# Reordered hand-over from the last layer's final chunks to the tile-by-tile output projection and layernorm, on the scalar, tensor and vector engines

A Trainium2 kernel in raw Bass, reviewed for correctness before it was run.

## The reference

~~~python
import numpy as np
import jax
import jax.numpy as jnp
def _softmax(x, axis=-1):
    return jax.nn.softmax(x, axis=axis)
def _gelu(x):
    return jax.nn.gelu(x, approximate=True)
def _silu(x):
    return jax.nn.silu(x)
def _sigmoid(x):
    return jax.nn.sigmoid(x)
def _layernorm(x, axis=-1, eps=1e-05):
    m = jnp.mean(x, axis=axis, keepdims=True)
    v = jnp.var(x, axis=axis, keepdims=True)
    return (x - m) / jnp.sqrt(v + eps)
def _scatter_add(tgt, idx, src, axis=0):
    return tgt.at[idx].add(src)
def _segment_sum(src, seg, n):
    return jax.ops.segment_sum(src, seg, n)
kernel_name = 'mk_seq_postln_d1_jaxref_r8_d09523'
def setup_inputs(seed: int=0):
    np.random.seed(seed)
    _w = jnp.asarray
    def _L0_attn_setup():
        import jax, jax.numpy as jnp
        import numpy as np
        DEPTH, DIM, DFF, VOCAB = (4, 64, 256, 512)
        EPS = 1e-05
        def layernorm(x, w, b):
            mu = jnp.mean(x, axis=-1, keepdims=True)
            var = jnp.mean((x - mu) ** 2, axis=-1, keepdims=True)
            return (x - mu) * jax.lax.rsqrt(var + EPS) * w + b
        def sconv(x, phazor_c, last_conv_c):
            B, L, D = x.shape
            r = jnp.abs(phazor_c)
            p = jnp.tanh(r) * jnp.exp(1j * jnp.angle(phazor_c))
            prog = p[None, :] ** jnp.arange(L, dtype=jnp.float32)[:, None]
            filt_fft = jnp.fft.fft(prog, n=2 * L, axis=0)
            x_fft = jnp.fft.fft(x.astype(jnp.complex64), n=2 * L, axis=1)
            conv = jnp.fft.ifft(filt_fft[None] * x_fft, axis=1)[:, :L]
            conv = conv + last_conv_c[None, None, :] * prog[None] * p[None, None, :]
            return conv.real.astype(x.dtype)
        def _forward(x, Win, bin, ln1_w, ln1_b, phz_re, phz_im, lc_re, lc_im, sc_lin, ln2_w, ln2_b, W1, b1, W2, b2, lnl_w, lnl_b, Wout, bout):
            h = jnp.einsum('blv,dv->bld', x, Win) + bin
            def body(h, p):
                l1w, l1b, pr, pi, lr, li, scl, l2w, l2b, w1, b1_, w2, b2_ = p
                y = jax.nn.silu(layernorm(h, l1w, l1b))
                y = sconv(y, pr + 1j * pi, lr + 1j * li)
                h = h + y * scl
                y = layernorm(h, l2w, l2b)
                y = jax.nn.silu(jnp.einsum('bld,fd->blf', y, w1) + b1_)
                y = jnp.einsum('blf,df->bld', y, w2) + b2_
                return (h + y, None)
            xs = (ln1_w, ln1_b, phz_re, phz_im, lc_re, lc_im, sc_lin, ln2_w, ln2_b, W1, b1, W2, b2)
            h, _ = jax.lax.scan(body, h, xs)
            h = layernorm(h, lnl_w, lnl_b)
            return jnp.einsum('bld,vd->blv', h, Wout) + bout
        key = jax.random.key(seed)
        ks = jax.random.split(key, 20)
        f32 = jnp.float32
        inp = {}
        inp['x'] = jax.random.normal(ks[0], (2, 512, VOCAB), dtype=f32)
        inp['Win'] = jax.random.normal(ks[1], (DIM, VOCAB), dtype=f32) * VOCAB ** (-0.5)
        inp['bin'] = jnp.zeros((DIM,), f32)
        inp['ln1_w'] = jnp.ones((DEPTH, DIM), f32)
        inp['ln1_b'] = jnp.zeros((DEPTH, DIM), f32)
        ang = 2 * np.pi * jnp.arange(DIM, dtype=f32) / DIM
        mag = jnp.abs(jax.random.normal(ks[2], (DEPTH, DIM), dtype=f32))
        inp['phz_re'] = mag * jnp.cos(ang)[None]
        inp['phz_im'] = mag * jnp.sin(ang)[None]
        inp['lc_re'] = jax.random.normal(ks[3], (DEPTH, DIM), dtype=f32)
        inp['lc_im'] = jax.random.normal(ks[4], (DEPTH, DIM), dtype=f32)
        inp['sc_lin'] = jnp.ones((DEPTH, DIM), f32)
        inp['ln2_w'] = jnp.ones((DEPTH, DIM), f32)
        inp['ln2_b'] = jnp.zeros((DEPTH, DIM), f32)
        inp['W1'] = jax.random.normal(ks[5], (DEPTH, DFF, DIM), dtype=f32) * DIM ** (-0.5)
        inp['b1'] = jnp.zeros((DEPTH, DFF), f32)
        inp['W2'] = jax.random.normal(ks[6], (DEPTH, DIM, DFF), dtype=f32) * DFF ** (-0.5)
        inp['b2'] = jnp.zeros((DEPTH, DIM), f32)
        inp['lnl_w'] = jnp.ones((DIM,), f32)
        inp['lnl_b'] = jnp.zeros((DIM,), f32)
        inp['Wout'] = jax.random.normal(ks[7], (VOCAB, DIM), dtype=f32) * DIM ** (-0.5)
        inp['bout'] = jnp.zeros((VOCAB,), f32)
        return inp
    _L0_attn_in = _L0_attn_setup()
    def _L0_ffn_setup():
        import jax, jax.numpy as jnp
        import numpy as np
        H = 512
        I = 1376
        CS = 8
        CB = 8192
        def _dequant(codebook, idx):
            return codebook[idx].reshape(idx.shape[0], -1)
        key = jax.random.key(seed)
        k0, k1, k2, k3, k4 = jax.random.split(key, 5)
        x = jax.random.normal(k0, (4, 256, H), dtype=jnp.float32)
        codebook = jax.random.normal(k1, (CB, CS), dtype=jnp.float32)
        idx_gate = jax.random.randint(k2, (I, H // CS), 0, CB, dtype=jnp.int32)
        idx_up = jax.random.randint(k3, (I, H // CS), 0, CB, dtype=jnp.int32)
        idx_down = jax.random.randint(k4, (H, I // CS), 0, CB, dtype=jnp.int32)
        return {'x': x, 'codebook': codebook, 'idx_gate': idx_gate, 'idx_up': idx_up, 'idx_down': idx_down}
    _L0_ffn_in = _L0_ffn_setup()
    _d = {'L0_attn_x': _L0_attn_in['x'], 'L0_attn_Win': _L0_attn_in['Win'], 'L0_attn_bin': _L0_attn_in['bin'], 'L0_attn_ln1_w': _L0_attn_in['ln1_w'], 'L0_attn_ln1_b': _L0_attn_in['ln1_b'], 'L0_attn_phz_re': _L0_attn_in['phz_re'], 'L0_attn_phz_im': _L0_attn_in['phz_im'], 'L0_attn_lc_re': _L0_attn_in['lc_re'], 'L0_attn_lc_im': _L0_attn_in['lc_im'], 'L0_attn_sc_lin': _L0_attn_in['sc_lin'], 'L0_attn_ln2_w': _L0_attn_in['ln2_w'], 'L0_attn_ln2_b': _L0_attn_in['ln2_b'], 'L0_attn_W1': _L0_attn_in['W1'], 'L0_attn_b1': _L0_attn_in['b1'], 'L0_attn_W2': _L0_attn_in['W2'], 'L0_attn_b2': _L0_attn_in['b2'], 'L0_attn_lnl_w': _L0_attn_in['lnl_w'], 'L0_attn_lnl_b': _L0_attn_in['lnl_b'], 'L0_attn_Wout': _L0_attn_in['Wout'], 'L0_attn_bout': _L0_attn_in['bout'], 'L0_ffn_codebook': _L0_ffn_in['codebook'], 'L0_ffn_idx_gate': _L0_ffn_in['idx_gate'], 'L0_ffn_idx_up': _L0_ffn_in['idx_up'], 'L0_ffn_idx_down': _L0_ffn_in['idx_down']}
    _x0 = _d['L0_attn_x']
    _d['L0_attn_x'] = jax.random.normal(jax.random.fold_in(jax.random.key(seed), 1), (1, 2048, 512), dtype=_x0.dtype)
    del _x0
    return _d
def reference(L0_attn_x, L0_attn_Win, L0_attn_bin, L0_attn_ln1_w, L0_attn_ln1_b, L0_attn_phz_re, L0_attn_phz_im, L0_attn_lc_re, L0_attn_lc_im, L0_attn_sc_lin, L0_attn_ln2_w, L0_attn_ln2_b, L0_attn_W1, L0_attn_b1, L0_attn_W2, L0_attn_b2, L0_attn_lnl_w, L0_attn_lnl_b, L0_attn_Wout, L0_attn_bout, L0_ffn_codebook, L0_ffn_idx_gate, L0_ffn_idx_up, L0_ffn_idx_down):
    def _L0_attn_ref(x, Win, bin, ln1_w, ln1_b, phz_re, phz_im, lc_re, lc_im, sc_lin, ln2_w, ln2_b, W1, b1, W2, b2, lnl_w, lnl_b, Wout, bout):
        import jax, jax.numpy as jnp
        import numpy as np
        DEPTH, DIM, DFF, VOCAB = (4, 64, 256, 512)
        EPS = 1e-05
        def layernorm(x, w, b):
            mu = jnp.mean(x, axis=-1, keepdims=True)
            var = jnp.mean((x - mu) ** 2, axis=-1, keepdims=True)
            return (x - mu) * jax.lax.rsqrt(var + EPS) * w + b
        def sconv(x, phazor_c, last_conv_c):
            B, L, D = x.shape
            r = jnp.abs(phazor_c)
            p = jnp.tanh(r) * jnp.exp(1j * jnp.angle(phazor_c))
            prog = p[None, :] ** jnp.arange(L, dtype=jnp.float32)[:, None]
            filt_fft = jnp.fft.fft(prog, n=2 * L, axis=0)
            x_fft = jnp.fft.fft(x.astype(jnp.complex64), n=2 * L, axis=1)
            conv = jnp.fft.ifft(filt_fft[None] * x_fft, axis=1)[:, :L]
            conv = conv + last_conv_c[None, None, :] * prog[None] * p[None, None, :]
            return conv.real.astype(x.dtype)
        def _forward(x, Win, bin, ln1_w, ln1_b, phz_re, phz_im, lc_re, lc_im, sc_lin, ln2_w, ln2_b, W1, b1, W2, b2, lnl_w, lnl_b, Wout, bout):
            h = jnp.einsum('blv,dv->bld', x, Win) + bin
            def body(h, p):
                l1w, l1b, pr, pi, lr, li, scl, l2w, l2b, w1, b1_, w2, b2_ = p
                y = jax.nn.silu(layernorm(h, l1w, l1b))
                y = sconv(y, pr + 1j * pi, lr + 1j * li)
                h = h + y * scl
                y = layernorm(h, l2w, l2b)
                y = jax.nn.silu(jnp.einsum('bld,fd->blf', y, w1) + b1_)
                y = jnp.einsum('blf,df->bld', y, w2) + b2_
                return (h + y, None)
            xs = (ln1_w, ln1_b, phz_re, phz_im, lc_re, lc_im, sc_lin, ln2_w, ln2_b, W1, b1, W2, b2)
            h, _ = jax.lax.scan(body, h, xs)
            h = layernorm(h, lnl_w, lnl_b)
            return jnp.einsum('bld,vd->blv', h, Wout) + bout
        return _forward(x, Win, bin, ln1_w, ln1_b, phz_re, phz_im, lc_re, lc_im, sc_lin, ln2_w, ln2_b, W1, b1, W2, b2, lnl_w, lnl_b, Wout, bout)
    def _L0_ffn_ref(x, codebook, idx_gate, idx_up, idx_down):
        import jax, jax.numpy as jnp
        import numpy as np
        H = 512
        I = 1376
        CS = 8
        CB = 8192
        def _dequant(codebook, idx):
            return codebook[idx].reshape(idx.shape[0], -1)
        Wg = _dequant(codebook, idx_gate)
        Wu = _dequant(codebook, idx_up)
        Wd = _dequant(codebook, idx_down)
        g = jnp.einsum('bsh,ih->bsi', x, Wg)
        u = jnp.einsum('bsh,ih->bsi', x, Wu)
        h = jax.nn.silu(g) * u
        return jnp.einsum('bsi,hi->bsh', h, Wd)
    x = L0_attn_x
    x = _layernorm(x + _L0_attn_ref(x, L0_attn_Win, L0_attn_bin, L0_attn_ln1_w, L0_attn_ln1_b, L0_attn_phz_re, L0_attn_phz_im, L0_attn_lc_re, L0_attn_lc_im, L0_attn_sc_lin, L0_attn_ln2_w, L0_attn_ln2_b, L0_attn_W1, L0_attn_b1, L0_attn_W2, L0_attn_b2, L0_attn_lnl_w, L0_attn_lnl_b, L0_attn_Wout, L0_attn_bout), axis=-1)
    x = _layernorm(x + _L0_ffn_ref(x, L0_ffn_codebook, L0_ffn_idx_gate, L0_ffn_idx_up, L0_ffn_idx_down), axis=-1)
    return x
_drawn_inputs = setup_inputs
def setup_inputs(seed=0):
    import zlib
    import numpy as np
    out = dict(_drawn_inputs(seed))
    spreads = {'L0_attn_bin': (0.0, 0.1),
     'L0_attn_ln1_w': (1.0, 0.2),
     'L0_attn_ln1_b': (0.0, 0.1),
     'L0_attn_sc_lin': (1.0, 0.2),
     'L0_attn_ln2_w': (1.0, 0.2),
     'L0_attn_ln2_b': (0.0, 0.1),
     'L0_attn_b1': (0.0, 0.1),
     'L0_attn_b2': (0.0, 0.1),
     'L0_attn_lnl_w': (1.0, 0.2),
     'L0_attn_lnl_b': (0.0, 0.1),
     'L0_attn_bout': (0.0, 0.1)}
    factors = {'L0_attn_lc_re': 6.355, 'L0_attn_lc_im': 4.905}
    for name, (base, spread) in spreads.items():
        noise = np.random.default_rng([zlib.crc32(name.encode()), seed]).standard_normal(out[name].shape)
        drawn = base * np.exp(spread * noise) if base else spread * noise
        out[name] = jnp.asarray(drawn.astype(out[name].dtype))
    for name, factor in factors.items():
        out[name] = (out[name] * factor).astype(out[name].dtype)
    return out
~~~

## The kernel before

This version passed the check below.

Parts that the change does not touch are left out, as marked.

~~~python
from contextlib import ExitStack
import numpy as np
import concourse.bass as bass
from concourse import mybir
F32 = mybir.dt.float32
F32R = mybir.dt.float32r
I32 = mybir.dt.int32
U16 = mybir.dt.uint16
ALU = mybir.AluOpType
ACT = mybir.ActivationFunctionType
P = 128
EPS = 1e-5
TINY = 1e-30
LN1_W, LN1_B, SC_LIN, LN2_W, LN2_B, B2, PHZ_RE, PHZ_IM, LC_RE, LC_IM, B1 = range(11)
PER_LAYER = 12
COS_C, SIN_C, DECAY, STATE0, B1P, B2C = 12, 13, 14, 15, 16, 18
LAYER_COLS = 19
def build(nc, a, out):
    L, D = a["L0_attn_ln1_w"].shape
    T, V = a["L0_attn_x"].shape[1:]
    FF = a["L0_attn_W1"].shape[1]
    CB, CS = a["L0_ffn_codebook"].shape
    INNER = a["L0_ffn_idx_gate"].shape[0]
    C = 512
    NC = T // C
    NT = T // P
    TPC = C // P
    KT = V // P
    FK = FF // P
    FULL = INNER // P
    REST = INNER - FULL * P
    TILES = FULL + 1
    JG = V // CS
    JD = P // CS
    JP = 2 * JG
    QUADS = JP // 4
    UNIT = QUADS // 2
    TURNS, PARTS = 4, 4
    BOTH = (0, 5)
    POOLED = sorted([2 * k + 1 for k in range(FULL)] + [2 * k for k in BOTH])
    UP_AFTER = (0, 0, 4, 7, 13, 17, 20, 24, 25, 26, 30, 33)
    def place_of(unit):
        return unit // 2 if unit % 2 else FULL + BOTH.index(unit // 2)
    def turns_of(unit):
        return range(1, TURNS) if unit in POOLED else range(TURNS)
    ORDER = [(unit, turn, part) for unit in range(2 * TILES) for turn in turns_of(unit) for part in range(PARTS)]
    ALL_QUADS = len(ORDER)
    LOW = 512
    LT = LOW // P
    HIGH = CB // LOW
    NL = L * PER_LAYER
    LNL_W, LNL_B, BIN, ROWS = NL, NL + 1, NL + 2, NL + 3
    ITEMS = L * NC
    WRING = 4
    BCS = 5
    RING = 3
    UPS = 2
    LEAD = 4
    IRING = RING + 1
    SUB = 32
    CHOSEN = 5
    EARLY = 8
    AHEAD_QUADS = sum(unit < 2 for unit, _, _ in ORDER) + LEAD
    ODD_SHARES = 5
    FIRST_SHARES = 9
    AHEAD_STEPS = range(9, 17)
    TURN_DOWN = (4, 3)
    TURN_LAST = 20
    REFILL = 12
    FIRST_DOWN = 13
    def shares_of(k):
        return FIRST_SHARES if k == 0 else ODD_SHARES if k % 2 and k < FULL - 1 else len(quads_of(k)) // NC
    def chunk_at(k, slot):
        c, share = divmod(slot, shares_of(k))
        return c + (1 if k == 0 else 0), share
    def last_of(k):
        return NC + 1 if k % 2 and k < FULL - 1 else NC
    def turn_slot(k):
        return TURN_LAST if k == FULL - 1 else TURN_DOWN[k % 2]
    def quads_in(t):
        slots = AHEAD_QUADS - EARLY
        return range(EARLY + -(-t * slots // ITEMS), EARLY + -(-(t + 1) * slots // ITEMS))
    def cand_of(quad):
        return quad % 3 if quad < AHEAD_QUADS else (quad - AHEAD_QUADS) % 3
    def cand_freed_by(quad):
        return max((q for q in range(quad) if cand_of(q) == cand_of(quad)), default=-1)
    def quads_of(k):
        first, last = (min(ALL_QUADS, sum(unit < 2 * n + 2 for unit, _, _ in ORDER) + LEAD) for n in (k, k + 1))
        return range(first, last)
    def unit_of(quad):
# ... lines 91 to 99 left out
    def rows_in(unit):
        return P if unit // 2 < FULL else REST
    def width(quad):
        return rows_in(unit_of(quad))
# ... lines 104 to 108 left out
    parts = nc.dram_tensor("index_parts", (FULL, QUADS, 2, 4, P), U16).ap()
    parts_rest = nc.dram_tensor("index_parts_rest", (QUADS, 2, 4, REST), U16).ap()
    with ctx:
        def sb(name, shape, dt=F32, where=ctx):
            return where.enter_context(nc.sbuf_tensor(name, shape, dt))
        def sem(name):
            return ctx.enter_context(nc.semaphore(name))
        bank = [ctx.enter_context(nc.psum_tensor(f"bank{i}", [P, 512], F32)) for i in range(5)]
        cand = [ctx.enter_context(nc.psum_tensor(f"cand{i}", [P, 512], F32)) for i in range(3)]
# ... lines 118 to 122 left out
        idx_down = sb("idx_down", [P, KT, IRING * JD], I32)
        mv = sb("mv", [P, NT, 2])
        rstd = sb("rstd", [P, NT])
        shift = sb("shift", [P, NT])
        eps = sb("eps", [P, 1])
# ... lines 128 to 196 left out
        def act_of(k):
            return (act_hi[:, k % 2, :], act_lo[:, k % 2, :]) if k < FULL else act_rest
        def wd_of(k):
            return wd[k % 2] if k < FULL else wd_rest
        sem_names = """consts_made masks_made iotas_made eps_made means_made centre_made
            first_index_in index_in index_down_in index_up_kept idx_cleared first_split idx_split rows_in x_in0 x_in1 x_in2 x_in3 w_in bout_in book_in
            parts_turned parts_kept parts_out0 parts_out1 parts_out2 turned_x x_kept turned_w w_kept rows_turned cols_made sums_made b1_made bout_sum bout_made
            h_sum h_begun phase_sqrt phase_tanh q_made mag_made link layer_made book_made
            sq1_made var1 rs1_made normed1 silu_made turned_back scanned damped rotated state_kept mixed h_mid
            sq2_made var2 rs2_made normed2 spread ff_made ff_back h_made hn_made
            attn_out x_added stats_made aggregated rstd_made shift_made x1_made x1_turned x1_hi x1_lo
            bc_in0 bc_in1 bc_in2 bc_in3 bc_in4 one_hot_made candidates chosen_made summed picked_hi picked_lo
            up_in0 up_in1 down_in0 down_in1 down_in2 turned_down w_hi w_lo gate_made up_made gate_silu product act_hi_made act_lo_made
            down_made down_added out_normed stored""".split()
        s = {n: sem(n) for n in sem_names}
        ROW_DMAS = 10 + FK + 3
        block = ctx.enter_context(nc.Block())
        @block.sync
        def _(sp):
# ... lines 216 to 218 left out
            def spread_parts(quad):
# ... lines 220 to 223 left out
                if quad >= BCS:
                    sp.wait_ge(s["chosen_made"], quad - BCS + 1)
                whole = parts[n] if n < FULL else parts_rest
                src = whole[slot:slot + 1].rearrange("o m j p -> o (m j p)").to_broadcast([P, 8 * nw])
                sp.dma_start(bc[quad % BCS][:, 0:8 * nw], src).then_inc(s[f"bc_in{quad % BCS}"], 16)
            def parts_out(k):
                sp.wait_ge(s["parts_kept"], k + 1)
                whole, nw = (parts[k], P) if k < FULL else (parts_rest, REST)
                for m in range(2):
                    sp.dma_start(whole[:, m, :, :], parts_t[k % 3][:, m, 0:nw]).then_inc(s[f"parts_out{k % 3}"], 16)
            def refill(k):
                columns = JD if k < FULL else REST // CS
                done = k - IRING
                sp.wait_ge(s[f"down_in{done % RING}"], 16 * KT * JD * (done // RING + 1))
# ... lines 238 to 282 left out
        def _(pool):
# ... lines 284 to 305 left out
            def gather_up(n):
                pool.wait_ge(s["index_up_kept"], 2 if POOLED[n] >= 2 else 1)
                if n >= UPS:
                    pool.wait_ge(s["summed"], rounds_through(POOLED[n - UPS]))
# ... lines 310 to 314 left out
            def gather_down(k, q):
                if q == 0:
                    pool.wait_ge(s["index_down_in"], 16 * (1 + max(0, k - IRING + 1)))
                    if k >= RING:
                        pool.wait_ge(s["turned_down"], k - RING + 1)
                for j in range(JD if k < FULL else REST // CS):
                    column = k % IRING * JD + j
                    pool.indirect_dma_start(stage_down[k % RING][:, q, j * CS:(j + 1) * CS], None, a["L0_ffn_codebook"],
# ... lines 323 to 331 left out
        def _(act):
# ... lines 333 to 340 left out
            for c in range(1, NC):
                load_x(c)
            def root(dst, src):
                return act.activation(dst, src, ACT.Abs_reciprocal_sqrt, bias=eps[0:dst.shape[0], :])
            def keep_parts(k, src):
# ... lines 346 to 370 left out
            def square1(i):
                if i < NC:
                    act.wait_ge(s["h_begun"], i + 1)
                else:
                    act.wait_ge(s["h_made"], i - NC + 1)
                if i:
# ... lines 377 to 409 left out
            def normalize(t, shifted, signal):
                act.wait_ge(s["shift_made"], shifted)
                act.activation(x[:, t, :], x[:, t, :], ACT.Identity, bias=shift[:, t:t + 1], scale=rstd[:, t:t + 1]).then_inc(s[signal], 1)
            def keep_x1(t):
                act.wait_ge(s["x1_turned"], t + 1)
                act.activation(x1t_hi[t // TPC][:, :, (t % TPC) * P:(t % TPC + 1) * P],
                               turned_x1[t % 2][:, :].rearrange("p (k n) -> p k n", k=KT), ACT.Copy).then_inc(s["x1_hi"], 1)
            def square2(i):
                c = i % NC
                act.wait_ge(s["h_mid"], i + 1)
                if i >= 2:
                    act.wait_ge(s["var2"], i - 1)
                act.activation(sq2[i % 2], h[:, c * C:(c + 1) * C], ACT.Square).then_inc(s["sq2_made"], 1)
            def root1(i):
                act.wait_ge(s["var1"], i + 1)
                if i:
                    act.wait_ge(s["normed1"], min(i, ITEMS))
                if i > ITEMS:
                    act.wait_ge(s["hn_made"], i - ITEMS)
                root(rs1, bank[1][:, :]).then_inc(s["rs1_made"], 1)
            def root2(i):
                act.wait_ge(s["var2"], i + 1)
                if i:
                    act.wait_ge(s["normed2"], i)
                root(rs2, bank[2][:, :]).then_inc(s["rs2_made"], 1)
            def silus(i):
                lay = cols[:, i // NC, :]
                act.wait_ge(s["spread"], i + 1)
                if i:
                    act.wait_ge(s["ff_back"], i)
                for k in range(FK):
                    done = act.activation(ff[:, k, :], bank[1 + k][:, :], ACT.Silu, bias=lay[:, B1P + k:B1P + k + 1])
                done.then_inc(s["ff_made"], 1)
            kept = 0
            for t in range(ITEMS):
                root1(t)
                if t >= 2:
                    root2(t - 2)
                lay = cols[:, t // NC, :]
                act.wait_ge(s["normed1"], t + 1)
                if t:
                    act.wait_ge(s["scanned"], t)
                act.activation(y, xn, ACT.Silu, bias=lay[:, LN1_B:LN1_B + 1], scale=lay[:, LN1_W:LN1_W + 1]).then_inc(s["silu_made"], 1)
                if t >= 2:
                    silus(t - 2)
                if t:
                    square2(t - 1)
                square1(t + 1)
                act.preload_act_table(ACT.Abs_reciprocal_sqrt)
                while kept < unit_of(quads_in(t)[0]):
                    keep_picked(kept)
                    kept += 1
            root1(ITEMS)
            root2(ITEMS - 2)
            square2(ITEMS - 1)
            silus(ITEMS - 2)
            square1(ITEMS + 1)
            root1(ITEMS + 1)
            root2(ITEMS - 1)
            for n in range(NT + 2):
                if n == 2:
                    silus(ITEMS - 1)
                    square1(ITEMS + 2)
                if n == 4:
                    root1(ITEMS + 2)
                if n == 5:
                    square1(ITEMS + 3)
                if n == 7:
                    root1(ITEMS + 3)
                if n >= 2:
                    keep_x1(n - 2)
                if 1 <= n <= NT:
                    normalize(n - 1, n, "x1_made")
                if n < NT:
                    act.wait_ge(s["aggregated"], n + 1)
                    root(rstd[:, n:n + 1], mv[:, n, 1:2]).then_inc(s["rstd_made"], 1)
            def down_hi(k, n):
                act.wait_ge(s["turned_down"], k + 1)
                act.activation(wd_of(k)[0:n, 0, :], bank[2][0:n, :], ACT.Copy).then_inc(s["w_hi"], 1)
            def silu(k, n, c):
                done = NC * k + c
                act.wait_ge(s["gate_made"], done + 1)
                if done >= 2:
                    act.wait_ge(s["act_lo_made"], done - 1)
                act.activation(prod[0:n, c % 2, :], bank[0][0:n, :], ACT.Silu).then_inc(s["gate_silu"], 1)
            silu(0, P, 0)
            def product_hi(k, n, c):
                act.wait_ge(s["product"], NC * k + c + 1)
                act.activation(act_of(k)[0][0:n, c * C:(c + 1) * C], prod[0:n, c % 2, :], ACT.Copy).then_inc(s["act_hi_made"], 1)
            for k in range(FULL):
                shares = shares_of(k)
                quads = quads_of(k)
                for slot, quad in enumerate(quads):
                    c, share = chunk_at(k, slot)
                    if c < NC and share == shares // 2:
                        silu(k, P, c)
                    if 1 <= c < last_of(k) and share == 1:
                        product_hi(k, P, c - 1)
                    if slot == turn_slot(k):
                        down_hi(k, P)
                    if ends_unit(quad - 2):
                        keep_picked(unit_of(quad - 2))
                if k % 2 == 0:
                    product_hi(k, P, NC - 1)
            keep_picked(2 * TILES - 1)
            product_hi(FULL - 1, P, NC - 1)
            def out_roots(tiles, n, measured):
                act.wait_ge(s["aggregated"], NT + measured)
                tiles = slice(tiles, tiles + n)
                root(rstd[:, tiles], mv[:, tiles, 1:2].rearrange("p t o -> p (t o)")).then_inc(s["rstd_made"], 1)
            def out_chunk(c):
                out_roots(c * TPC, TPC, (c + 1) * TPC)
                for t in range(c * TPC, (c + 1) * TPC):
                    normalize(t, NT + c + 1, "out_normed")
            for c in range(NC):
                silu(FULL, REST, c)
                product_hi(FULL, REST, c)
                if c == 0:
                    down_hi(FULL, REST)
                if c >= 2:
                    out_chunk(c - 2)
            out_chunk(NC - 2)
            for n in range(TPC):
                t = (NC - 1) * TPC + n
                out_roots(t, 1, t + 1)
                normalize(t, NT + NC + n, "out_normed")
        @block.tensor
        def _(pe):
# ... lines 538 to 558 left out
            def candidates(quad):
# ... lines 560 to 563 left out
                if quad == AHEAD_QUADS:
                    pe.wait_ge(s["x_added"], NT - 1)
                elif quad == AHEAD_QUADS + 1:
                    pe.wait_ge(s["x1_lo"], NT - 1)
                elif quad == AHEAD_QUADS + 2:
                    pe.wait_ge(s["x1_lo"], NT)
                for m in range(2):
# ... lines 571 to 673 left out
            turn_x(15, bank[1])
            h_in(3, bank[2])
            candidates(3)
            add_up(2)
            pe.wait_ge(s["idx_split"], 1)
            pe.wait_ge(s["x_kept"], 15)
            turn_parts(1, bank[0])
            pe.wait_ge(s["x_kept"], 16)
            turn_parts(2, bank[1])
            pe.wait_ge(s["h_begun"], 4)
            turn_parts(3, bank[2])
            candidates(4)
            add_up(3)
            for k in range(4, TILES):
                pe.wait_ge(s["parts_kept"], k - 2)
                turn_parts(k, bank[(k - 1) % 3])
                if k in (5, 7, 9):
                    candidates(k // 2 + 3)
                    add_up(k // 2 + 2)
            pe.wait_ge(s["parts_kept"], TILES)
            pe.wait_ge(s["layer_made"], 1)
            pe.wait_ge(s["means_made"], 1)
            def turn_x1(tile):
                pe.wait_ge(s["x1_made"], tile + 1)
                if tile >= 2:
                    pe.wait_ge(s["x1_lo"], tile - 1)
                else:
                    pe.wait_ge(s["chosen_made"], AHEAD_QUADS)
                for k in range(KT):
                    done = pe.transpose(turned_x1[tile % 2][:, k * P:(k + 1) * P], x[:, tile, k * P:(k + 1) * P], ident[:, :])
                done.then_inc(s["x1_turned"], 1)
            def project(tile):
                c = tile // TPC
                pe.wait_ge(s["hn_made"], c + 1)
                if tile >= 2:
                    pe.wait_ge(s["x_added"], tile - 1)
                elif tile:
                    pe.wait_ge(s["picked_lo"], 2)
                else:
                    pe.wait_ge(s["chosen_made"], AHEAD_QUADS)
                mm(projected[tile % 2][:, :], hn[c % 2][:, (tile % TPC) * P:(tile % TPC + 1) * P], woutt[:, :]
                   ).then_inc(s["attn_out"], 1)
            def mixed(i):
                pe.wait_ge(s["damped"], i + 1)
                if i:
                    pe.wait_ge(s["h_mid"], i)
                if i >= 2:
                    pe.wait_ge(s["h_made"], min(ITEMS - NC + 1, i - 1))
                mm(bank[0][:, :], mix[:, i // NC, :], d[i % 2]).then_inc(s["mixed"], 1)
            def variance1(i):
                pe.wait_ge(s["sq1_made"], i + 1)
                if i >= 3:
                    pe.wait_ge(s["ff_made"], min(ITEMS, i - 2))
                if i > ITEMS:
                    pe.wait_ge(s["rs1_made"], i)
                mm(bank[1][:, :], mean_p[0:D, :], sq1[0:D, :]).then_inc(s["var1"], 1)
            def variance2(i):
                t = i + 2
                pe.wait_ge(s["sq2_made"], i + 1)
                if t < ITEMS and t % NC:
                    pe.wait_ge(s["state_kept"], t // NC * (NC - 1) + t % NC)
                if i:
                    pe.wait_ge(s["ff_made"], i)
                mm(bank[2][:, :], mean_p[D:P, :], sq2[i % 2][D:P, :]).then_inc(s["var2"], 1)
            def back(i):
                pe.wait_ge(s["ff_made"], i + 1)
                pe.wait_ge(s["h_mid"], i + 2 if i < ITEMS - 3 else ITEMS)
                if i:
                    pe.wait_ge(s["h_made"], i)
                for k in range(FK):
                    done = mm(bank[0][:, :], w2t[:, i // NC, k, :], ff[:, k, :], k == 0, k == FK - 1)
                done.then_inc(s["ff_back"], 1)
            def spread(i):
                pe.wait_ge(s["normed2"], i + 1)
                pe.wait_ge(s["rs1_made"], min(ITEMS + 2, i + 3))
                pe.wait_ge(s["rs2_made"], i + 1)
                for k in range(FK):
                    half = slice(k * D, (k + 1) * D)
                    done = mm(bank[1 + k][:, :], w1t[half, i // NC, :], g2[half, :])
                done.then_inc(s["spread"], 1)
            for t in range(ITEMS):
                quads = quads_in(t)
                if t % NC:
                    pe.wait_ge(s["scanned"], t)
                    if t >= 3:
                        pe.wait_ge(s["ff_made"], t - 2)
                    mm(bank[2][:, 0:1], turn[:, t // NC, :], g[:, C - 1:C]).then_inc(s["rotated"], 1)
                variance1(t)
                if t >= 2:
                    variance2(t - 2)
                if t >= 3:
                    back(t - 3)
                candidates(quads[0])
                if t >= 2:
                    spread(t - 2)
                if t:
                    mixed(t - 1)
                for quad in quads[1:]:
                    candidates(quad)
                for quad in quads:
                    add_up(quad - 1)
            def turn_down(k, n):
                if k % 2 or k == FULL:
                    pe.wait_ge(s["w_lo"], k)
                elif k:
                    pe.wait_ge(s["down_added"], NT * (k // 2))
                else:
                    pe.wait_ge(s["ff_made"], ITEMS)
                pe.wait_ge(s[f"down_in{k % RING}"], 16 * KT * (k // RING * JD + n // CS))
                for q in range(KT):
                    done = pe.transpose(bank[2][0:n, q * P:(q + 1) * P], stage_down[k % RING][:, q, 0:n], ident[:, :])
                done.then_inc(s["turned_down"], 1)
            def hidden(k, n, c, share, shares):
                done = NC * k + c
                count = 2 * KT * 3
                for m in range(share * count // shares, (share + 1) * count // shares):
                    is_up, (q, part) = m // (KT * 3), divmod(m % (KT * 3), 3)
                    first, last = m % (KT * 3) == 0, m % (KT * 3) == KT * 3 - 1
                    wt = w[(2 * k + is_up) % WRING]
                    dst, made, seen = (1, "up_made", "product") if is_up else (0, "gate_made", "gate_silu")
                    if c == 0 and first:
                        pe.wait_ge(s["picked_lo"], 2 * k + is_up + 1)
                    if m == 0 and k == 0:
                        pe.wait_ge(s["x1_lo"], (c + 1) * TPC)
                    if first and done:
                        pe.wait_ge(s[seen], done)
                    if first and not done:
                        pe.wait_ge(s["h_made"], ITEMS)
                        pe.wait_ge(s["rs1_made"], ITEMS + NC)
                    now = mm(bank[dst][0:n, :], wt[:, part // 2, q, 0:n], (x1t_hi, x1t_lo, x1t_hi)[part][c][:, q, :], first, last)
                    if last:
                        now.then_inc(s[made], 1)
            mixed(ITEMS - 1)
            variance1(ITEMS)
            variance2(ITEMS - 2)
            back(ITEMS - 3)
            project(0)
            spread(ITEMS - 2)
            project(1)
            variance1(ITEMS + 1)
            variance2(ITEMS - 1)
            back(ITEMS - 2)
            for n in range(1, NT + 1):
                if n == 3:
                    variance1(ITEMS + 2)
                    back(ITEMS - 1)
                if n == 6:
                    variance1(ITEMS + 3)
                if n + 1 < NT:
                    project(n + 1)
                if n == 1:
                    spread(ITEMS - 1)
                if n in AHEAD_STEPS:
                    hidden(0, P, 0, n - AHEAD_STEPS[0], len(AHEAD_STEPS))
                turn_x1(n - 1)
            def down(k, tiles, t, banks):
                i = (k - 1) // 2
                if t == 0:
                    pe.wait_ge(s["w_lo"], k + 1)
                if t % TPC == 0:
                    pe.wait_ge(s["act_hi_made"], NC * k + t // TPC + 1)
                    pe.wait_ge(s["act_lo_made"], NC * k + t // TPC + 1)
                if t >= len(banks):
                    pe.wait_ge(s["down_added"], NT * i + t + 1 - len(banks))
                tok = slice(t * P, (t + 1) * P)
                for m, tile in enumerate(tiles):
                    n = P if tile < FULL else REST
                    hi, lo = act_of(tile)
                    done = exact3(banks[t % len(banks)], (hi[0:n, tok], lo[0:n, tok]),
                                  (wd_of(tile)[0:n, 0, :], wd_of(tile)[0:n, 1, :]), m == 0, m == len(tiles) - 1)
                done.then_inc(s["down_made"], 1)
            for k in range(FULL):
                shares = shares_of(k)
                quads = quads_of(k)
                for slot in range(len(quads) + 1):
                    if slot < len(quads):
                        candidates(quads[slot])
                    if slot:
                        c, share = chunk_at(k, slot - 1)
                        if c < NC:
                            hidden(k, P, c, share, shares)
                    if slot == turn_slot(k):
                        turn_down(k, P)
                    if k % 2 and k < FULL - 1 and 0 <= slot - FIRST_DOWN < NT:
                        down(k, (k - 1, k), slot - FIRST_DOWN, (bank[2][:, :],))
                    if slot < len(quads):
                        if quads[slot] > AHEAD_QUADS:
                            add_up(quads[slot] - 2)
            add_up(ALL_QUADS - 1)
            for c in range(NC + 1):
                if c < NC:
                    hidden(FULL, REST, c, 0, 1)
                if c == 0:
                    turn_down(FULL, REST)
                else:
                    for t in range((c - 1) * TPC, c * TPC):
                        down(FULL, (FULL - 2, FULL - 1, FULL), t, (bank[2][:, :], cand[0][:, :], cand[1][:, :], cand[2][:, :]))
        @block.vector
        def _(v):
            chained = [0]
            def link(ins):
                chained[0] += 1
                ins.then_inc(s["link"], 1)
                v.wait_ge(s["link"], chained[0])
# ... lines 878 to 939 left out
            S = [small[:, n, :] for n in range(12)]
# ... lines 941 to 1047 left out
            def measure(t, n):
                stats = (stats_in if n < NT else stats_out)[:, t, :]
                v.bn_stats(stats, x[:, t, :]).then_inc(s["stats_made"], 1)
            def aggregate(t, n):
                v.wait_ge(s["stats_made"], n + 1)
                v.bn_aggr(mv[:, t, :], (stats_in if n < NT else stats_out)[:, t, :]).then_inc(s["aggregated"], 1)
            def make_shift(first, n, roots):
                v.wait_ge(s["rstd_made"], roots)
                tiles = slice(first, first + n)
                v.scalar_tensor_tensor(shift[:, tiles], mv[:, tiles, 0:1].rearrange("p t o -> p (t o)"), -1.0, rstd[:, tiles],
                                       ALU.mult, ALU.mult).then_inc(s["shift_made"], 1)
            def keep_lo(t):
# ... lines 1060 to 1063 left out
            def add_mixed(i):
# ... lines 1065 to 1067 left out
                tt(hc, hc, bank[0][:, :], ALU.add).then_inc(s["h_mid"], 1)
            def norm2(i):
                lay = cols[:, i // NC, :]
                v.wait_ge(s["rs2_made"], i + 1)
                v.wait_ge(s["h_mid"], i + 1)
                if i:
                    v.wait_ge(s["spread"], i)
                v.scalar_tensor_tensor(g2, h[:, i % NC * C:(i % NC + 1) * C], lay[:, LN2_W:LN2_W + 1], rs2,
                                       ALU.mult, ALU.mult).then_inc(s["normed2"], 1)
            def add_back(i):
                hc = h[:, i % NC * C:(i % NC + 1) * C]
                v.wait_ge(s["ff_back"], i + 1)
                v.wait_ge(s["h_mid"], i + 1)
                v.scalar_tensor_tensor(hc, bank[0][:, :], cols[:, i // NC, B2C:B2C + 1], hc, ALU.add, ALU.add).then_inc(s["h_made"], 1)
            def norm_last(c):
                v.wait_ge(s["rs1_made"], ITEMS + c + 1)
                v.wait_ge(s["h_made"], ITEMS - NC + c + 1)
                if c >= 2:
                    v.wait_ge(s["attn_out"], (c - 1) * TPC)
                v.scalar_tensor_tensor(hn[c % 2][0:D, :], h[0:D, c * C:(c + 1) * C], last_cols[0:D, 0:1], rs1[0:D, :], ALU.mult, ALU.mult
                                       ).then_inc(s["hn_made"], 1)
            for t in range(ITEMS):
                l, c = divmod(t, NC)
                quads = quads_in(t)
                if c:
                    v.wait_ge(s["rotated"], l * (NC - 1) + c)
                    v.tensor_copy(state[:, :], bank[2][:, 0:1]).then_inc(s["state_kept"], 1)
                one_hots(quads[0] + 1)
                v.wait_ge(s["rs1_made"], t + 1)
                if t < NC:
                    v.wait_ge(s["h_begun"], t + 1)
                else:
                    v.wait_ge(s["h_made"], t - NC + 1)
                if t:
                    v.wait_ge(s["silu_made"], t)
                tt(xn, h[:, c * C:(c + 1) * C], rs1, ALU.mult).then_inc(s["normed1"], 1)
                if t >= 3:
                    add_back(t - 3)
                if t >= 2:
                    norm2(t - 2)
                v.wait_ge(s["silu_made"], t + 1)
                tt(u, y, tab[:, l, :], ALU.mult).then_inc(s["turned_back"], 1)
                v.wait_ge(s["turned_back"], t + 1)
                if c:
                    v.wait_ge(s["state_kept"], l * (NC - 1) + c)
                begin = state[:, :] if c else cols[:, l, STATE0:STATE0 + 1]
                v.tensor_tensor_scan(g, cols[:, l, DECAY:DECAY + 1].to_broadcast([P, C]), u, begin, ALU.mult, ALU.add
                                     ).then_inc(s["scanned"], 1)
                v.wait_ge(s["scanned"], t + 1)
                if t >= 2:
                    v.wait_ge(s["mixed"], t - 1)
                tt(d[t % 2], g, tab[:, l, :], ALU.mult).then_inc(s["damped"], 1)
                choose(quads[0])
                if t:
                    add_mixed(t - 1)
                for quad in quads[1:]:
                    one_hots(quad + 1)
                    choose(quad)
            for b in range(2):
                v.memset(hn[b][D:D + 1, :], 1.0)
            add_mixed(ITEMS - 1)
            norm_last(0)
            norm2(ITEMS - 2)
            add_back(ITEMS - 3)
            for n in range(NT + 2):
                if n == 1:
                    norm2(ITEMS - 1)
                    add_back(ITEMS - 2)
                if n == 2:
                    norm_last(1)
                if n == 4:
                    add_back(ITEMS - 1)
                if n == 5:
                    norm_last(2)
                if n == 8:
                    norm_last(3)
                if n < NT:
                    v.wait_ge(s["attn_out"], n + 1)
                    tt(x[:, n, :], x[:, n, :], projected[n % 2][:, :], ALU.add).then_inc(s["x_added"], 1)
                if 1 <= n <= NT:
                    make_shift(n - 1, 1, n)
                if n < NT:
                    v.wait_ge(s["x_added"], n + 1)
                    measure(n, n)
                if n >= 2:
                    keep_lo(n - 2)
                if n < NT:
                    aggregate(n, n)
            def down_lo(k, n):
                v.wait_ge(s["w_hi"], k + 1)
                tt(wd_of(k)[0:n, 1, :], bank[2][0:n, :], wd_of(k)[0:n, 0, :].bitcast(F32), ALU.subtract).then_inc(s["w_lo"], 1)
            def product(k, n, c):
                v.wait_ge(s["up_made"], NC * k + c + 1)
                v.wait_ge(s["gate_silu"], NC * k + c + 1)
                pc = prod[0:n, c % 2, :]
                tt(pc, pc, bank[1][0:n, :], ALU.mult).then_inc(s["product"], 1)
            def product_lo(k, n, c):
                v.wait_ge(s["act_hi_made"], NC * k + c + 1)
                tok = slice(c * C, (c + 1) * C)
                tt(act_of(k)[1][0:n, tok], prod[0:n, c % 2, :], act_of(k)[0][0:n, tok].bitcast(F32), ALU.subtract
                   ).then_inc(s["act_lo_made"], 1)
            def add_down(i, t, banks):
                v.wait_ge(s["down_made"], NT * i + t + 1)
                tt(x[:, t, :], x[:, t, :], banks[t % len(banks)], ALU.add).then_inc(s["down_added"], 1)
            for k in range(FULL):
                shares = shares_of(k)
                quads = quads_of(k)
                for slot, quad in enumerate(quads):
                    if slot == 0 and k % 2:
                        product(k - 1, P, NC - 1)
                    if quad + 1 < ALL_QUADS:
                        one_hots(quad + 1)
                    if slot == 0 and k % 2:
                        product_lo(k - 1, P, NC - 1)
                    if slot == turn_slot(k) + 1:
                        down_lo(k, P)
                    if k % 2 and k < FULL - 1 and 0 <= slot - 1 - FIRST_DOWN < NT:
                        add_down(k // 2, slot - 1 - FIRST_DOWN, (bank[2][:, :],))
                    if quad > AHEAD_QUADS:
                        choose(quad - 1)
                    c, share = chunk_at(k, slot)
                    if 1 <= c < last_of(k) and share == 1:
                        product(k, P, c - 1)
# ... lines 1191 to 1217 left out
_INS = ["L0_attn_x", "L0_attn_Win", "L0_attn_bin", "L0_attn_ln1_w", "L0_attn_ln1_b", "L0_attn_phz_re", "L0_attn_phz_im",
# ... lines 1219 to 1221 left out
def kernel(**inputs):
# ... lines 1223 to 1226 left out
    for name in _INS:
        array = np.ascontiguousarray(inputs[name])
        arrays[f"in_{name}"] = array
        args[name] = nc.dram_tensor(f"in_{name}", array.shape, mybir.dt.from_np(array.dtype), kind="ExternalInput").ap()
    shape = inputs["L0_attn_x"].shape
    out = nc.dram_tensor("out_x", shape, F32, kind="ExternalOutput").ap()
# ... lines 1233 to 1236 left out
~~~

## The change

The change shortens the drain of the 16-item recurrent pipeline into the first post-layernorm. The variance and root of the last item are pulled ahead of the feed-forward of the last two items. The two `spread` matmuls and the two `silus` are brought close together, and the first tile's reciprocal root is taken early through `tile_root`. That groups the root and Silu activations, so the scalar engine should switch tables less often, and `root1` of the last two chunks comes a step sooner. The waits in `variance1`, `variance2` and `spread` are rewritten for the new order.

~~~diff
--- before.py
+++ after.py
@@ -458,32 +458,36 @@
                 act.preload_act_table(ACT.Abs_reciprocal_sqrt)
                 while kept < unit_of(quads_in(t)[0]):
                     keep_picked(kept)
                     kept += 1
+            def tile_root(n):
+                act.wait_ge(s["aggregated"], n + 1)
+                root(rstd[:, n:n + 1], mv[:, n, 1:2]).then_inc(s["rstd_made"], 1)
             root1(ITEMS)
             root2(ITEMS - 2)
             square2(ITEMS - 1)
+            root2(ITEMS - 1)
+            tile_root(0)
             silus(ITEMS - 2)
+            silus(ITEMS - 1)
             square1(ITEMS + 1)
-            root1(ITEMS + 1)
-            root2(ITEMS - 1)
-            for n in range(NT + 2):
+            for n in range(1, NT + 2):
                 if n == 2:
-                    silus(ITEMS - 1)
                     square1(ITEMS + 2)
+                if n == 3:
+                    root1(ITEMS + 2)
                 if n == 4:
-                    root1(ITEMS + 2)
-                if n == 5:
                     square1(ITEMS + 3)
-                if n == 7:
+                if n == 6:
                     root1(ITEMS + 3)
                 if n >= 2:
                     keep_x1(n - 2)
                 if 1 <= n <= NT:
                     normalize(n - 1, n, "x1_made")
+                if n == 1:
+                    root1(ITEMS + 1)
                 if n < NT:
-                    act.wait_ge(s["aggregated"], n + 1)
-                    root(rstd[:, n:n + 1], mv[:, n, 1:2]).then_inc(s["rstd_made"], 1)
+                    tile_root(n)
             def down_hi(k, n):
                 act.wait_ge(s["turned_down"], k + 1)
                 act.activation(wd_of(k)[0:n, 0, :], bank[2][0:n, :], ACT.Copy).then_inc(s["w_hi"], 1)
             def silu(k, n, c):
@@ -722,18 +726,20 @@
                 mm(bank[0][:, :], mix[:, i // NC, :], d[i % 2]).then_inc(s["mixed"], 1)
             def variance1(i):
                 pe.wait_ge(s["sq1_made"], i + 1)
                 if i >= 3:
-                    pe.wait_ge(s["ff_made"], min(ITEMS, i - 2))
+                    pe.wait_ge(s["ff_made"], i - 2 if i <= ITEMS else ITEMS)
                 if i > ITEMS:
                     pe.wait_ge(s["rs1_made"], i)
                 mm(bank[1][:, :], mean_p[0:D, :], sq1[0:D, :]).then_inc(s["var1"], 1)
             def variance2(i):
                 t = i + 2
                 pe.wait_ge(s["sq2_made"], i + 1)
                 if t < ITEMS and t % NC:
                     pe.wait_ge(s["state_kept"], t // NC * (NC - 1) + t % NC)
-                if i:
+                if i == ITEMS - 1:
+                    pe.wait_ge(s["rs2_made"], i)
+                elif i:
                     pe.wait_ge(s["ff_made"], i)
                 mm(bank[2][:, :], mean_p[D:P, :], sq2[i % 2][D:P, :]).then_inc(s["var2"], 1)
             def back(i):
                 pe.wait_ge(s["ff_made"], i + 1)
@@ -744,10 +750,10 @@
                     done = mm(bank[0][:, :], w2t[:, i // NC, k, :], ff[:, k, :], k == 0, k == FK - 1)
                 done.then_inc(s["ff_back"], 1)
             def spread(i):
                 pe.wait_ge(s["normed2"], i + 1)
-                pe.wait_ge(s["rs1_made"], min(ITEMS + 2, i + 3))
-                pe.wait_ge(s["rs2_made"], i + 1)
+                pe.wait_ge(s["rs1_made"], min(ITEMS + 1, i + 3))
+                pe.wait_ge(s["rs2_made"], i + 1 if i < ITEMS - 2 else ITEMS)
                 for k in range(FK):
                     half = slice(k * D, (k + 1) * D)
                     done = mm(bank[1 + k][:, :], w1t[half, i // NC, :], g2[half, :])
                 done.then_inc(s["spread"], 1)
@@ -806,24 +812,24 @@
             mixed(ITEMS - 1)
             variance1(ITEMS)
             variance2(ITEMS - 2)
             back(ITEMS - 3)
+            variance2(ITEMS - 1)
             project(0)
             spread(ITEMS - 2)
             project(1)
+            spread(ITEMS - 1)
+            back(ITEMS - 2)
             variance1(ITEMS + 1)
-            variance2(ITEMS - 1)
-            back(ITEMS - 2)
             for n in range(1, NT + 1):
+                if n == 2:
+                    back(ITEMS - 1)
                 if n == 3:
                     variance1(ITEMS + 2)
-                    back(ITEMS - 1)
-                if n == 6:
+                if n == 5:
                     variance1(ITEMS + 3)
                 if n + 1 < NT:
                     project(n + 1)
-                if n == 1:
-                    spread(ITEMS - 1)
                 if n in AHEAD_STEPS:
                     hidden(0, P, 0, n - AHEAD_STEPS[0], len(AHEAD_STEPS))
                 turn_x1(n - 1)
             def down(k, tiles, t, banks):
@@ -1125,18 +1131,18 @@
                     choose(quad)
             for b in range(2):
                 v.memset(hn[b][D:D + 1, :], 1.0)
             add_mixed(ITEMS - 1)
+            norm2(ITEMS - 2)
             norm_last(0)
-            norm2(ITEMS - 2)
             add_back(ITEMS - 3)
             for n in range(NT + 2):
                 if n == 1:
                     norm2(ITEMS - 1)
+                if n == 2:
                     add_back(ITEMS - 2)
-                if n == 2:
                     norm_last(1)
-                if n == 4:
+                if n == 3:
                     add_back(ITEMS - 1)
                 if n == 5:
                     norm_last(2)
                 if n == 8:
~~~

## The check

The check is the build for the chip, then a run in the instruction-level simulator with its race detector on. The run must end, and the outputs must be finite and agree with the reference within bounds. The ways it can end:

A. it passes
B. a data race: two accesses to the same memory (SBUF, PSUM or DRAM) that nothing orders, a PSUM bank conflict among them
C. a semaphore race: a wait that different increments can meet, or an increment or clear that is not ordered with a wait and can change what the wait sees
D. deadlock or hang: instructions wait on each other for ever, whether the build finds the cycle, the simulator stops, or the run times out
E. NaN or inf turns up in an output or on the way
F. wrong values: finite, but they differ from the reference by more than the check allows
G. a read of memory that was never written or still holds another tile's data, or an access out of bounds
H. the build refuses the kernel: no space, an operand or instruction that the hardware rules do not allow, or a check of the builder such as low-precision accumulation
I. the chip stops the program with an error

## The review, before the run

Constants: ITEMS = 16, NC = 4, NT = 16, TPC = 4, FK = 2. The raw semaphores are the only ordering between engines. `bank[1]` carries `variance1` and `spread` k=0. `bank[2]` carries `variance2` and `spread` k=1. `bank[0]` carries `mixed` and `back`.

**New tail orders**
- PE: mixed(15), variance1(16), variance2(14), back(13), variance2(15), project(0), spread(14), project(1), spread(15), back(14), variance1(17). back(15) comes at n=2.
- ACT: root1(16), root2(14), square2(15), root2(15), tile_root(0), silus(14), silus(15), square1(17), then the tile loop.
- DVE: add_mixed(15), norm2(14), norm_last(0), add_back(13), tile 0, norm2(15), tile 1. add_back(14) follows at n=2 and add_back(15) at n=3.

**Least trusted: `bank[1]` and `bank[2]` between spread(14) and spread(15)**
- silus(14) on ACT reads `bank[1 + k][:, :]` after `spread` ≥ 15. spread(15) on PE writes the same two banks. The index has no parity, so nothing is double-buffered.
- spread(15) waits for normed2 ≥ 16, rs1_made ≥ min(17, 18) = 17 and rs2_made ≥ 16. None of these follows silus(14).
  - rs1_made 17 is root1(16) and rs2_made 16 is root2(15). Both precede silus(14) in ACT's program.
  - normed2 16 is norm2(15), which waits for rs2_made 16, h_mid 16 and `spread` ≥ 15. `spread` ≥ 15 says only that spread(14) was written, not that it was read.
- Only project(1) lies between the two spreads. It waits for hn_made 1 and picked_lo 2.
- In the main loop the protection is indirect. variance1(t) waits for ff_made t-2 just before spread(t-2). In the old tail, variance1(17) and variance2(15) both waited for ff_made 15 before spread(15).
- Now variance2(15) waits for rs2_made 15 instead, and variance1(17) comes after spread(15). back(14), which does wait for ff_made 15, is also issued after spread(15). The edge has disappeared.
- The window is real. After spread(14), DVE can run norm2(15) as soon as tile 0 is aggregated. ACT at that point runs tile_root(0), perhaps a Silu table load of over 1 µs, then two 512-wide activations. PE can write both banks before or during those reads. The PSUM page of the Trainium skill says a PE write alongside another engine's access to one bank and quadrant is a collision, not an arbitrated access.
- If PE wrote both banks before those reads and this went unreported, item 14 would get item 15's pre-activation, so values would also be wrong.

**Checked and safe**
- variance2(15) on `bank[2]`: rs2_made 15 covers root2(14), and the earlier ff_made 14 covers silus(13).
- spread(14): rs1_made 17 protects variance1(16)'s result, and rs2_made 16 protects variance2(15)'s.
- variance1(17): ff_made 16 follows silus(15), which needs spread 16 and ff_back 15. Both are earlier in PE order.
- `bank[0]`: back(13) waits for h_mid 16, back(14) for h_made 14, back(15) for h_made 15.
- `g2`: norm2(15) waits for spread 15. `rs2`: root2(15) waits for normed2 15. `ff`: silus(15) waits for ff_back 15.
- `rs1`: root1(17..19) wait for hn_made 1..3. `sq2`: square2(15) waits for var2 14.
- `rstd_made` and `aggregated` still rise once per tile, in order 0 to 15.
- Deadlock: tile_root(0) needs project(0), which needs root1(16) and norm_last(0), all earlier. silus(15) needs back(14), which needs ff_made 15 from silus(14). add_back(14) at n=2 feeds back(15) at PE n=2. root1(18) at n=3 and root1(19) at n=6 follow variance1 at n=3 and n=5. No cycle.
- hidden(0) from n=9 waits for h_made 16 and rs1_made 20, so it is safe.
- Shapes, dtypes, allocations and arithmetic are unchanged.

Chances: A 4%, B 86%, C 2%, D 2%, E 0.5%, F 4%, G 0.5%, H 0.5%, I 0.5%.

Forecast: B.

## The result

The version failed with a data race.

~~~text
PsumBankConflict: PSUM bank conflict (core 0): PE WRITE(bank1) and the earlier Activation READ(bank1) both use PSUM bank 1, partitions 0-31, and nothing orders them: the earlier instruction is Activation instruction #162 and engine PE is only synchronized with Activation instructions through #160. Two engines may not access one 2048-byte PSUM bank within the same 32-partition quadrant at the same time, reads included and whether or not their bytes overlap (here partitions 0-127 on Activation and 0-127 on PE): the bank is one single-ported RAM per partition and the hardware does not arbitrate. On trn2 the NEFF runs to completion and NRT reports TRAINIUM_NC_ERROR_TYPE_PSUM_COLLISION (NRT_EXEC_COMPLETED_WITH_ERR, code 1004), a colliding read can return corrupted data and a colliding Activation or DVE write is mostly dropped; measured for every pairing of a PE write, an Activation read or write and a DVE read or write in one block, clean across quadrants and across banks. Order the two with a semaphore wait, or put them on different banks. (neuron-cc's scheduler fences such pairs, in a pass concourse does not run; Tile serializes the accesses to each PSUM bank.)
Prior Instruction I-4202 : ACT Activation wait:S[ff_back]>=14 out=[dt.float32@work_set+5632:[[7168, 128], [1, 512]]] in=[dt.float32@bank1_set:[[512, 128], [1, 512]], dt.float32@cols_set+73:[[76, 128], [1, 1]], 1, 0] func=ActivationFunctionType.Silu 
Current Instruction I-5556 :  PE Matmult wait:S[rs2_made]>=16 out=[dt.float32@bank1_set:[[512, 128], [1, 512]]] in=[dt.float32@work_set+5120:[[7168, 64], [1, 512]], dt.float32@w1t_set+384:[[512, 64], [1, 128]]] start_tensor_calc=True stop_tensor_calc=True tile_size=(64, 128) tile_position=(0, 0) 
~~~

## The repair

A later version passed the same check. Against the failing version:

~~~diff
--- before.py
+++ after.py
@@ -745,18 +745,20 @@
                 pe.wait_ge(s["ff_made"], i + 1)
                 pe.wait_ge(s["h_mid"], i + 2 if i < ITEMS - 3 else ITEMS)
                 if i:
                     pe.wait_ge(s["h_made"], i)
                 for k in range(FK):
                     done = mm(bank[0][:, :], w2t[:, i // NC, k, :], ff[:, k, :], k == 0, k == FK - 1)
                 done.then_inc(s["ff_back"], 1)
             def spread(i):
                 pe.wait_ge(s["normed2"], i + 1)
+                if i == ITEMS - 1:
+                    pe.wait_ge(s["ff_made"], i)
                 pe.wait_ge(s["rs1_made"], min(ITEMS + 1, i + 3))
                 pe.wait_ge(s["rs2_made"], i + 1 if i < ITEMS - 2 else ITEMS)
                 for k in range(FK):
                     half = slice(k * D, (k + 1) * D)
                     done = mm(bank[1 + k][:, :], w1t[half, i // NC, :], g2[half, :])
                 done.then_inc(s["spread"], 1)
             for t in range(ITEMS):
                 quads = quads_in(t)
                 if t % NC:
~~~

## Why

The fault is that `spread(15)` on PE has no wait that `silus(14)` on ACT must satisfy, although both use the same two banks.

**The two instructions**
- The ACT instruction in the message is a Silu that reads `bank1` and carries `wait:S[ff_back]>=14`. `silus(i)` issues `act.wait_ge(s["ff_back"], i)`, so this is `silus(14)`, k=0.
- The PE instruction writes `bank1`, reads `w1t_set+384` (layer 3 at 128 columns each) and carries `wait:S[rs2_made]>=16`. In the new code both `spread(14)` and `spread(15)` end with that wait.
- `silus(14)` waits for `spread` ≥ 15, which `spread(14)` itself supplies. The unordered later write is therefore `spread(15)`.

**Why nothing orders them**
- `spread(15)` waits for `normed2` ≥ 16, `rs1_made` ≥ min(17, 18) = 17 and `rs2_made` ≥ 16.
- Those values come from norm2(15), root1(16) and root2(15). norm2(15) needs `spread` ≥ 15, which says that `spread(14)` wrote the banks, not that ACT read them.
- In ACT's program, root2(15), `tile_root(0)` and the k=0 Silu of `silus(14)` are three consecutive activations. If activations are numbered consecutively, they are #160, #161 and #162. That matches "only synchronized with Activation instructions through #160": the newest ACT result PE has seen is root2(15).

**How the edge was lost**
- Before the change, `variance1(17)` and `variance2(15)` both waited for `ff_made` ≥ 15. Both stood ahead of `spread(15)` in PE order, so `spread(15)` inherited the ordering.
- `variance2(15)` now stands before `spread(14)`. It could not keep that wait: it would precede in PE order the `spread(14)` on which `silus(14)`, the 15th increment, depends. It waits for `rs2_made` ≥ 15 instead.
- `variance1(17)` and `back(14)`, which also demand `ff_made` ≥ 15 or more, now come after `spread(15)`.

**The repair**
- The lines `if i == ITEMS - 1:` and `pe.wait_ge(s["ff_made"], i)` put `ff_made` ≥ 15 in front of the matmuls of `spread(15)`.
- `silus(0)` to `silus(14)` give exactly 15 increments. Each sits on the last Silu of its trip, after the reads of both banks. The wait therefore covers `bank[1]` and also `bank[2]`, which the message does not name but which has the same gap by the same count.
- It adds no cycle. `silus(14)` needs `spread(14)` and `back(13)`, both earlier on PE. `tile_root(0)` ahead of it needs `project(0)`, also earlier.
- This is a real ordering of the write after the reads, so it cures the fault rather than silencing the check. The repaired version passed with this as its only shown difference.

**Lines not at fault**
The tile loop renumbering, `tile_root`, the moved `norm2`, `norm_last` and `add_back` calls, and the new `variance1` bound are all left unchanged by the repair, in the later version that passed. Only the removed cover of `spread(15)` needed replacing.

**Not settled**
The message shows that the accesses are unordered, not that they overlapped in time. A failure on `bank[2]` alone was not run.

## On a chip

Yes, it could do harm, depending on timing. By the code, PE may write `bank[1]` and `bank[2]` while ACT still reads them or before it does. The PSUM page of the Trainium skill says that such a collision raises an error (the run ends with status 1004) and that colliding reads mostly return wrong data. If the write came wholly first, item 14 would be given item 15's pre-activations. No chip run is shown.

## The review in hindsight

The review named the right pair, `spread(15)` against `silus(14)`, and the right letter. The deciding step was tracing each of the three waits of `spread(15)` back to its producer and finding that none of them follows `silus(14)`; of the two made on ACT it says: "Both precede silus(14) in ACT's program." It read `spread` ≥ 15 correctly as "written, not … read".

It also showed where the old order came from, the `ff_made` 15 waits in `variance1(17)` and `variance2(15)`, and that the change moved or replaced each of them. The tool's "only synchronized with Activation instructions through #160" agrees with its tracing, in which root2(15) is the latest ACT event that `spread(15)` waits for. The repair adds exactly the edge it reported missing. No real flaw shows in the argument.

## What to carry to other kernels

When instructions are reordered on an engine, list for each one the waits it inherited from the instructions that used to stand in front of it. A buffer may be guarded only by a neighbour's wait, and moving or weakening that neighbour drops the guard without any visible edit at the buffer. For a PSUM bank that is written again, look for a wait on a signal that follows the last read on each engine that reads it: a wait on the previous write, or on some earlier result of the same reading engine, does not show that the reader has finished.
